# A change to a kernel

A Trainium2 kernel in raw Bass. Each change is traced through the code before it is run; then its result is given, and at the end why.

## The inputs

From the reference program:

~~~python
kernel_name = 'mk_dlrm_tower_d1_rec_r8_42eb0e'
~~~

The reference program's inputs, by name, type and shape:

~~~text
dense_ctx: float32 [512, 16]
ids: int32 [512, 39]
tbl_0: float32 [125000, 16]
tbl_1: float32 [12500, 16]
tbl_2: float32 [1250, 16]
tbl_3: float32 [1000, 16]
tbl_4: float32 [1250, 16]
tbl_5: float32 [1000, 16]
tbl_6: float32 [125000, 16]
tbl_7: float32 [1250, 16]
tbl_8: float32 [1250, 16]
tbl_9: float32 [125000, 16]
tbl_10: float32 [125000, 16]
tbl_11: float32 [12500, 16]
tbl_12: float32 [1250, 16]
tbl_13: float32 [125000, 16]
tbl_14: float32 [1000, 16]
tbl_15: float32 [125000, 16]
tbl_16: float32 [1250, 16]
tbl_17: float32 [1000, 16]
tbl_18: float32 [1250, 16]
tbl_19: float32 [1250, 16]
tbl_20: float32 [1000, 16]
tbl_21: float32 [1250, 16]
tbl_22: float32 [1000, 16]
tbl_23: float32 [125000, 16]
tbl_24: float32 [125000, 16]
tbl_25: float32 [1250, 16]
tbl_26: float32 [1250, 16]
tbl_27: float32 [125000, 16]
tbl_28: float32 [1000, 16]
tbl_29: float32 [125000, 16]
tbl_30: float32 [1250, 16]
tbl_31: float32 [1000, 16]
tbl_32: float32 [1250, 16]
tbl_33: float32 [1000, 16]
tbl_34: float32 [1250, 16]
tbl_35: float32 [125000, 16]
tbl_36: float32 [125000, 16]
tbl_37: float32 [1250, 16]
tbl_38: float32 [1250, 16]
W_top1: float32 [272, 512]
b_top1: float32 [512]
W_top2: float32 [512, 256]
b_top2: float32 [256]
W_top3: float32 [256, 1]
L0_rec_W0: float32 [1, 1521, 128]
L0_rec_W1: float32 [1, 4992, 128]
~~~

## The kernel

This version passes the check below.

~~~python
from contextlib import ExitStack
import concourse.bass as bass
from concourse import mybir
F32 = mybir.dt.float32
BF16 = mybir.dt.bfloat16
F16 = mybir.dt.float16
F32R = mybir.dt.float32r
I32 = mybir.dt.int32
ACT = mybir.ActivationFunctionType
ALU = mybir.AluOpType
B, M, D = 512, 39, 16
H = 128
CH = 128
NCH = B // CH
BB = 32
NB = CH // BB
GB = 8
NG = BB // GB
COLS = BB * D
P3 = 3 * M
NT = 7
ROWS = [P3] * 6 + [2 * M]
DVE_ROUNDS = (1, 3, 5)
ACT_TO = [n - sum(m < n for m in DVE_ROUNDS) for n in range(NT + 1)]
DVE_TO = [n - ACT_TO[n] for n in range(NT + 1)]
DVE_X1_AT = 4
LAG = 2
MO = M + 1
GC = MO * GB
DENSE, F1, F2 = 16, 512, 256
M1, M2 = F1 // 128, F2 // 128
SP = 125
VOCAB = [125000, 12500, 1250, 1000, 1250, 1000, 125000, 1250, 1250, 125000, 125000, 12500, 1250, 125000, 1000, 125000,
         1250, 1000, 1250, 1250, 1000, 1250, 1000, 125000, 125000, 1250, 1250, 125000, 1000, 125000, 1250, 1000, 1250,
         1000, 1250, 125000, 125000, 1250, 1250]
ORDER = [f for v in (1250, 1000) for f in range(M) if VOCAB[f] == v] + [f for f in range(M) if VOCAB[f] > 1250]
SETS = [(0, 8, 10), (8, 8, 10), (16, 9, 8)]
NS = 25
def build_tower(nc, ids, tables, pair_w_a, pair_w_b, touches, select, w1, w_top1, w_dense, b_top1, w_top2, b_top2, w_top3,
                dense_t, ident_b, ident_f, own_row, small_ids, row_ids, small_tables, y):
    with ExitStack() as ctx:
        def sb(name, shape, dt=F32):
            return ctx.enter_context(nc.sbuf_tensor(name, shape, dt))
        def bank(name):
            return ctx.enter_context(nc.psum_tensor(name, [128, 512], F32))
        def sem(name):
            return ctx.enter_context(nc.semaphore(name))
        ids_sb = sb("ids_sb", [128, NCH * M], I32)
        wa = sb("wa", [P3, NT, H])
        wb = sb("wb", [P3, NT, H])
        pair_w = sb("pair_w", [P3, NT, H])
        pair_w_hi = sb("pair_w_hi", [P3, NT, H], F32R)
        pair_w_lo = sb("pair_w_lo", [P3, NT, H], F32R)
        touch = sb("touch", [P3, NT, 2 * M])
        sel = sb("sel", [P3, NT, P3], BF16)
        wt1 = sb("wt1", [128, 2, F1])
        wtd = sb("wtd", [DENSE, F1])
        bt1 = sb("bt1", [128, M1])
        wt2 = sb("wt2", [128, M1, F2])
        bt2 = sb("bt2", [128, M2])
        wt3 = sb("wt3", [128, M2])
        dense_sb = sb("dense_sb", [DENSE, B])
        idb = sb("idb", [128, 128], BF16)
        idf = sb("idf", [128, 128])
        own = sb("own", [128, GB])
        emb = sb("emb", [128, NCH * M * D])
        rest = sb("rest", [128, M * D])
        parts = sb("parts", [128, 3, M, D], BF16)
        x3 = sb("x3", [P3, CH, D], BF16)
        x1h = sb("x1h", [H, COLS])
        x1_hi = sb("x1_hi", [128, 2, NG * H], F32R)
        x1_lo = sb("x1_lo", [128, 2, NG * H], F32R)
        xs_hi = sb("xs_hi", [128, NG, M], F32R)
        xs_lo = sb("xs_lo", [128, NG, M], F32R)
        xblk_hi = sb("xblk_hi", [128, 2, NG, MO, GB], F32R)
        xblk_lo = sb("xblk_lo", [128, 2, NG, MO, GB], F32R)
        z2 = sb("z2", [128, CH])
        h1 = sb("h1", [128, M1, CH])
        h2 = sb("h2", [128, M2, CH])
        y_sb = sb("y_sb", [1, B])
        with ExitStack() as early:
            def sb_early(name, shape, dt=F32):
                return early.enter_context(nc.sbuf_tensor(name, shape, dt))
            small_ids_i = sb_early("small_ids_i", [SP, NS * CH], I32)
            small_ids_h = sb_early("small_ids_h", [SP, NS * CH], F16)
            row_id = sb_early("row_id", [SP, len(SETS), 10])
            tab = [sb_early(f"tab{n}", [SP, w, rows, D]) for n, (_, w, rows) in enumerate(SETS)]
            tab_parts = [sb_early(f"tab_parts{n}", [SP, w, rows, 3, D], BF16) for n, (_, w, rows) in enumerate(SETS)]
            onehot = [sb_early(f"onehot{n}", [SP, rows, w, CH], BF16) for n, (_, w, rows) in enumerate(SETS)]
        prod = sb("prod", [128, NT, COLS])
        prod_hi = sb("prod_hi", [128, 2, NT, COLS], F32R)
        prod_lo = sb("prod_lo", [128, 2, NT, COLS], F32R)
        g_sb = sb("g_sb", [128, MO, CH])
        w1_sb = sb("w1_sb", [128, M, H])
        pair_bank = [bank("pair_bank0"), bank("pair_bank1")]
        turn_bank = bank("turn_bank")
        x1_bank = bank("x1_bank")
        x1_turn_bank = bank("x1_turn_bank")
        g_bank = [bank("g_bank0"), bank("g_bank1")]
        misc_bank = bank("misc_bank")
        look_bank = [pair_bank[0], pair_bank[1], g_bank[0]]
        ids_in = sem("ids_in")
        pair_w_in = sem("pair_w_in")
        row_id_in = sem("row_id_in")
        small_ids_in = [sem(f"small_ids_in{n}") for n in range(len(SETS))]
        tab_in = [sem(f"tab_in{n}") for n in range(len(SETS))]
        small_ids_ok = sem("small_ids_ok")
        tab_hi = sem("tab_hi")
        tab_rest = sem("tab_rest")
        tab_mid = sem("tab_mid")
        tab_lo = sem("tab_lo")
        onehot_done = sem("onehot_done")
        looked_up = sem("looked_up")
        looked_ok = sem("looked_ok")
        small_in = sem("small_in")
        w1_in = sem("w1_in")
        mlp_in = sem("mlp_in")
        gathered = [sem(f"gathered{c}") for c in range(NCH)]
        chunk_in = sem("chunk_in")
        split_hi = sem("split_hi")
        split_left = sem("split_left")
        split_mid = sem("split_mid")
        split_done = sem("split_done")
        turned = sem("turned")
        x3_a = sem("x3_a")
        x3_b = sem("x3_b")
        pair_sel = sem("pair_sel")
        sq_done = sem("sq_done")
        hi_act = sem("hi_act")
        hi_dve = sem("hi_dve")
        lo_done = sem("lo_done")
        pair_w_add = sem("pair_w_add")
        pair_w_sum = sem("pair_w_sum")
        touched = sem("touched")
        pair_w_done = sem("pair_w_done")
        pair_w_split = sem("pair_w_split")
        ones_done = sem("ones_done")
        xt_done = sem("xt_done")
        xs_hi_done = sem("xs_hi_done")
        xs_lo_done = sem("xs_lo_done")
        xblk_done = sem("xblk_done")
        x1_mm = sem("x1_mm")
        x1_kept = sem("x1_kept")
        x1_turned = sem("x1_turned")
        x1_rounded = sem("x1_rounded")
        x1_done = sem("x1_done")
        g_mm = sem("g_mm")
        g_act = sem("g_act")
        g_dve = sem("g_dve")
        z2_mm = sem("z2_mm")
        z2_done = sem("z2_done")
        h1_mm = sem("h1_mm")
        h1_done = sem("h1_done")
        h2_mm = sem("h2_mm")
        h2_done = sem("h2_done")
        y_mm = sem("y_mm")
        mlp_through = sem("mlp_through")
        y_out = sem("y_out")
        def wait(eng, s, value):
            if not isinstance(value, int) or value > 0:
                eng.wait_ge(s, value)
        block = ctx.enter_context(nc.Block())
        @block.sync
        def _(sp):
            def land(c):
                sp.wait_ge(gathered[c], 16 * (M if c else M - NS))
                sp.sem_inc(chunk_in, 1)
            sp.dma_start(ids_sb[:, :], ids).then_inc(ids_in, 16)
            sp.dma_start(row_id[:, :, :], row_ids).then_inc(row_id_in, 16)
            for n, (f0, w, rows) in enumerate(SETS):
                of_set = slice(f0 * CH, (f0 + w) * CH)
                sp.dma_start(small_ids_i[:, of_set], small_ids[:, of_set].to_broadcast([SP, w * CH])).then_inc(small_ids_in[n], 16)
                sp.dma_start(tab[n][:, :, :, :], small_tables[n].rearrange("f (p r) d -> p f (r d)", p=SP)).then_inc(tab_in[n], 16)
            sp.dma_start(wa[:, :, :], pair_w_a).then_inc(pair_w_in, 16)
            sp.dma_start(wb[:, :, :], pair_w_b).then_inc(pair_w_in, 16)
            sp.dma_start(touch[:, :, :], touches).then_inc(pair_w_in, 16)
            sp.dma_start(sel[:, :, :], select).then_inc(small_in, 16)
            sp.dma_start(idb[:, :], ident_b).then_inc(small_in, 16)
            sp.dma_start(idf[:, :], ident_f).then_inc(small_in, 16)
            sp.dma_start(own[:, :], own_row).then_inc(small_in, 16)
            land(0)
            sp.wait_ge(looked_up, len(SETS))
            sp.dma_start(w1_sb[:, :, :], w1.rearrange("(i j) h -> j i h", i=M)).then_inc(w1_in, 16)
            sp.dma_start(wt1[:, :, :], w_top1.rearrange("(k p) n -> p k n", p=128)).then_inc(mlp_in, 16)
            sp.dma_start(wtd[:, :], w_dense).then_inc(mlp_in, 16)
            sp.dma_start(bt1[:, :], b_top1).then_inc(mlp_in, 16)
            sp.dma_start(wt2[:, :, :], w_top2.rearrange("(k p) n -> p k n", p=128)).then_inc(mlp_in, 16)
            sp.dma_start(bt2[:, :], b_top2).then_inc(mlp_in, 16)
            sp.dma_start(wt3[:, :], w_top3).then_inc(mlp_in, 16)
            sp.dma_start(dense_sb[:, :], dense_t).then_inc(mlp_in, 16)
            for c in range(1, NCH):
                land(c)
            sp.wait_ge(mlp_through, NCH + 1)
            sp.dma_start(y, y_sb[:, :]).then_inc(y_out, 16)
            sp.wait_ge(y_out, 16)
        @block.gpsimd
        def _(pool):
            pool.wait_ge(ids_in, 16)
            for c in range(NCH):
                for f in range(0 if c else NS, M):
                    at = (c * M + f) * D
                    pool.indirect_dma_start(
                        out=emb[:, at:at + D], out_offset=None, in_=tables[f],
                        in_offset=bass.IndirectOffsetOnAxis(ap=ids_sb[:, c * M + f:c * M + f + 1], axis=0),
                    ).then_inc(gathered[c], 16)
        @block.tensor
        def _(pe):
            def turn(c):
                pe.wait_ge(split_done, c + 1)
                wait(pe, mlp_through, c)
                for half, to in ((0, turn_bank), (1, misc_bank)):
                    if half:
                        wait(pe, xs_lo_done, NB * c)
                    out = to[0:P3, :].bitcast(BF16).rearrange("p (d b) -> p d b", b=CH)
                    for d in range(D // 2):
                        mm = pe.transpose(out[:, d, :], parts[:, :, :, half * D // 2 + d].rearrange("b q i -> b (q i)"),
                                          idb[:, :])
                    mm.then_inc(turned, 1)
            def select_pair(c, j, t):
                n = NT * (NB * c + j) + t
                wait(pe, sq_done, n - 1)
                pe.matmul(pair_bank[(j * NT + t) % 2][0:ROWS[t], :], sel[:, t, 0:ROWS[t]], x3[:, j * BB:(j + 1) * BB, :],
                          start=True, stop=True).then_inc(pair_sel, 1)
            def turn_x(c, j):
                k = NB * c + j
                wait(pe, xs_lo_done, k)
                for g in range(NG):
                    col = (j * NG + g) * GB
                    mm = pe.matmul(misc_bank[:, g * MO:g * MO + M], x3[:, col:col + GB, :], sel[:, NT - 1, M:2 * M],
                                   start=True, stop=True)
                mm.then_inc(xt_done, 1)
            def layer1(c, j, n):
                k = NB * c + j
                t = n
                pe.wait_ge(lo_done, NT * k + n + 1)
                if n == 0:
                    wait(pe, x1_kept, k)
                p = slice(0, ROWS[t])
                pe.matmul(x1_bank[:, :], pair_w_hi[p, t, :], prod_hi[p, j % 2, t, :], start=(n == 0), stop=False)
                pe.matmul(x1_bank[:, :], pair_w_hi[p, t, :], prod_lo[p, j % 2, t, :], start=False, stop=False)
                mm = pe.matmul(x1_bank[:, :], pair_w_lo[p, t, :], prod_hi[p, j % 2, t, :], start=False, stop=(n == NT - 1))
                if n == NT - 1:
                    mm.then_inc(x1_mm, 1)
            def turn_x1(c, j):
                k = NB * c + j
                pe.wait_ge(x1_kept, k + 1)
                wait(pe, x1_done, k)
                for g in range(NG):
                    mm = pe.transpose(x1_turn_bank[:, g * H:(g + 1) * H], x1h[:, g * 128:(g + 1) * 128], idf[:, :])
                mm.then_inc(x1_turned, 1)
            def contract_d(c, j, g):
                k = NB * c + j
                if g == 0:
                    pe.wait_ge(x1_done, k + 1)
                    pe.wait_ge(xblk_done, k + 1)
                wait(pe, g_dve if g % 2 else g_act, 2 * k + g // 2)
                out = g_bank[g % 2][:, 0:GC]
                units = slice(g * H, (g + 1) * H)
                b_hi, b_lo = (buf[:, j % 2, g, :, :].rearrange("p i b -> p (i b)") for buf in (xblk_hi, xblk_lo))
                pe.matmul(out, x1_hi[:, j % 2, units], b_hi, start=True, stop=False)
                pe.matmul(out, x1_hi[:, j % 2, units], b_lo, start=False, stop=False)
                pe.matmul(out, x1_lo[:, j % 2, units], b_hi, start=False, stop=True).then_inc(g_mm, 1)
            def layer2(c, i0, i1):
                if i0 == 0:
                    pe.wait_ge(g_act, 2 * NB * (c + 1))
                    pe.wait_ge(g_dve, 2 * NB * (c + 1))
                    pe.wait_ge(mlp_through, c + 1)
                for i in range(i0, i1):
                    mm = pe.matmul(turn_bank[:, 0:CH], w1_sb[:, i, :], g_sb[:, i, :], start=(i == 0), stop=(i == M - 1))
                if i1 == M:
                    mm.then_inc(z2_mm, 1)
            def mlp1(c):
                pe.wait_ge(z2_done, c + 1)
                for m in range(M1):
                    out = turn_bank[:, m * CH:(m + 1) * CH]
                    cols = slice(m * 128, (m + 1) * 128)
                    pe.matmul(out, wt1[:, 0, cols], g_sb[:, M, :], start=True, stop=False)
                    pe.matmul(out, wt1[:, 1, cols], z2[:, :], start=False, stop=False)
                    mm = pe.matmul(out, wtd[:, cols], dense_sb[:, bass.ds(c * CH, CH)], start=False, stop=True)
                mm.then_inc(h1_mm, 1)
            def mlp2(c):
                pe.wait_ge(h1_done, M1 * (c + 1))
                for m in range(M2):
                    for k in range(M1):
                        mm = pe.matmul(turn_bank[:, m * CH:(m + 1) * CH], wt2[:, k, m * 128:(m + 1) * 128], h1[:, k, :],
                                       start=(k == 0), stop=(k == M1 - 1))
                mm.then_inc(h2_mm, 1)
            def mlp3(c):
                pe.wait_ge(h2_done, M2 * (c + 1))
                for k in range(M2):
                    mm = pe.matmul(turn_bank[0:1, 0:CH], wt3[:, k:k + 1], h2[:, k, :], start=(k == 0), stop=(k == M2 - 1))
                mm.then_inc(y_mm, 1)
            def later_blocks(c, has_previous):
                for j in range(1, NB):
                    for n in range(NT):
                        select_pair(c, j, n)
                        layer1(c, j - 1, n)
                        if j >= 2 and n == 0:
                            turn_x1(c, j - 2)
                        if j >= 2 and n >= NT - NG + 1:
                            contract_d(c, j - 2, n - (NT - NG + 1))
                    if j >= 2:
                        contract_d(c, j - 2, NG - 1)
                    turn_x(c, j)
                    if has_previous:
                        (None, mlp1, mlp2, mlp3)[j](c - 1)
            for n, (f0, w, rows) in enumerate(SETS):
                pe.wait_ge(onehot_done, n + 1)
                pe.wait_ge(tab_hi, n + 1)
                pe.wait_ge(tab_mid, n + 1)
                pe.wait_ge(tab_lo, n + 1)
                for f in range(w):
                    for r in range(rows):
                        mm = pe.matmul(look_bank[n][:, f * 3 * D:(f + 1) * 3 * D], onehot[n][:, r, f, :],
                                       tab_parts[n][:, f, r, :, :], start=(r == 0), stop=(r == rows - 1))
                mm.then_inc(looked_up, 1)
            pe.wait_ge(small_in, 64)
            pe.wait_ge(looked_ok, len(SETS))
            turn(0)
            pe.wait_ge(pair_w_sum, 1)
            for t in range(NT):
                mm = pe.matmul(x1_turn_bank[0:2 * M, 0:H], touch[0:ROWS[t], t, :], pair_w[0:ROWS[t], t, :],
                               start=(t == 0), stop=(t == NT - 1))
            mm.then_inc(touched, 1)
            pe.wait_ge(x3_a, 1)
            pe.wait_ge(x3_b, 1)
            for t in range(NT):
                select_pair(0, 0, t)
            turn_x(0, 0)
            pe.wait_ge(pair_w_split, 2)
            pe.wait_ge(ones_done, 2)
            later_blocks(0, False)
            pe.wait_ge(w1_in, 16)
            pe.wait_ge(mlp_in, 16 * 7)
            def chunk(c):
                layer1(c - 1, 3, 0)
                layer1(c - 1, 3, 1)
                turn_x1(c - 1, 2)
                for n in range(2, 5):
                    layer1(c - 1, 3, n)
                turn(c)
                for n in range(5, NT):
                    layer1(c - 1, 3, n)
                for g in range(NG):
                    contract_d(c - 1, 2, g)
                    if g == 2:
                        turn_x1(c - 1, 3)
                pe.wait_ge(x3_a, c + 1)
                pe.wait_ge(x3_b, c + 1)
                select_pair(c, 0, 0)
                select_pair(c, 0, 1)
                for g in range(NG):
                    contract_d(c - 1, 3, g)
                    if g == 1:
                        select_pair(c, 0, 2)
                for n in range(4):
                    select_pair(c, 0, n + 3)
                    layer2(c - 1, n * 10, min(n * 10 + 10, M))
                turn_x(c, 0)
                later_blocks(c, True)
            with pe.Fori(1, NCH - 1) as c:
                chunk(c)
            c = NCH - 1
            chunk(c)
            turn_x1(c, 2)
            for n in range(NT):
                layer1(c, 3, n)
                if n >= NT - NG:
                    contract_d(c, 2, n - (NT - NG))
            turn_x1(c, 3)
            for g in range(NG):
                contract_d(c, 3, g)
            layer2(c, 0, M)
            mlp1(c)
            mlp2(c)
            mlp3(c)
        @block.vector
        def _(dve):
            def split_rest(c, f0=0):
                n = (M - f0) * D
                dve.wait_ge(split_hi, c + 1)
                dve.tensor_tensor(rest[:, 0:n], emb[:, bass.ds(c * M * D + f0 * D, n)],
                                  parts[:, 0, f0:M, :].rearrange("b i d -> b (i d)"),
                                  ALU.subtract).then_inc(split_left, 1)
            def split_lo(c, f0=0):
                n = (M - f0) * D
                dve.wait_ge(split_mid, c + 1)
                dve.wait_ge(split_left, c + 1)
                dve.tensor_tensor(parts[:, 2, f0:M, :].rearrange("b i d -> b (i d)"), rest[:, 0:n],
                                  parts[:, 1, f0:M, :].rearrange("b i d -> b (i d)"),
                                  ALU.subtract).then_inc(split_done, 1)
            def one_hot(n):
                f0, w, rows = SETS[n]
                dve.wait_ge(small_ids_ok, n + 1)
                for r in range(rows):
                    last = dve.tensor_scalar(onehot[n][:, r, :, :].rearrange("p w b -> p (w b)"),
                                             small_ids_h[:, f0 * CH:(f0 + w) * CH], row_id[:, n, r:r + 1], None,
                                             ALU.is_equal)
                last.then_inc(onehot_done, 1)
            def table_rest(n):
                dve.wait_ge(tab_hi, n + 1)
                dve.tensor_tensor(tab[n][:, :, :, :], tab[n][:, :, :, :], tab_parts[n][:, :, :, 0, :],
                                  ALU.subtract).then_inc(tab_rest, 1)
            def table_lo(n):
                dve.wait_ge(tab_mid, n + 1)
                dve.tensor_tensor(tab_parts[n][:, :, :, 2, :], tab[n][:, :, :, :], tab_parts[n][:, :, :, 1, :],
                                  ALU.subtract).then_inc(tab_lo, 1)
            def keep_turned(c):
                dve.wait_ge(turned, 2 * c + 1)
                dve.tensor_copy(x3[:, :, 0:D // 2].rearrange("p b d -> p d b"),
                                turn_bank[0:P3, :].bitcast(BF16).rearrange("p (d b) -> p d b", b=CH)).then_inc(x3_a, 1)
            def round_hi(c, j, t):
                k = NB * c + j
                dve.wait_ge(sq_done, NT * k + t + 1)
                wait(dve, x1_mm, k - 1)
                dve.tensor_copy(prod_hi[0:ROWS[t], j % 2, t, :], prod[0:ROWS[t], t, :]).then_inc(hi_dve, 1)
            def take_lo(c, j, t):
                k = NB * c + j
                if t in DVE_ROUNDS:
                    dve.wait_ge(hi_dve, len(DVE_ROUNDS) * k + DVE_TO[t + 1])
                else:
                    dve.wait_ge(hi_act, (NT - len(DVE_ROUNDS)) * k + ACT_TO[t + 1])
                wait(dve, x1_mm, k - 1)
                dve.tensor_tensor(prod_lo[0:ROWS[t], j % 2, t, :], prod[0:ROWS[t], t, :],
                                  prod_hi[0:ROWS[t], j % 2, t, :], ALU.subtract).then_inc(lo_done, 1)
            def tiles(c, j, n0, n1):
                for n in range(n0, n1):
                    if n - 1 in DVE_ROUNDS:
                        round_hi(c, j, n - 1)
                    if n >= LAG:
                        take_lo(c, j, n - LAG)
            def spread(c, j):
                k = NB * c + j
                x_turned = misc_bank[:, 0:NG * MO].rearrange("p (g i) -> p g i", g=NG)[:, :, 0:M]
                dve.wait_ge(xs_hi_done, k + 1)
                dve.tensor_tensor(xs_lo[:, :, :], x_turned, xs_hi[:, :, :], ALU.subtract).then_inc(xs_lo_done, 1)
                wait(dve, g_mm, NG * (k - 1))
                mine = own[:, :].unsqueeze(1).unsqueeze(1).to_broadcast([128, NG, M, GB])
                dve.tensor_tensor(xblk_hi[:, j % 2, :, 0:M, :], xs_hi[:, :, :].unsqueeze(3).to_broadcast([128, NG, M, GB]),
                                  mine, ALU.mult)
                dve.wait_ge(xs_lo_done, k + 1)
                dve.tensor_tensor(xblk_lo[:, j % 2, :, 0:M, :], xs_lo[:, :, :].unsqueeze(3).to_broadcast([128, NG, M, GB]),
                                  mine, ALU.mult).then_inc(xblk_done, 1)
            def take_x1_lo(c, j):
                k = NB * c + j
                dve.wait_ge(x1_rounded, k + 1)
                dve.tensor_tensor(x1_lo[:, j % 2, :], x1_turn_bank[:, :], x1_hi[:, j % 2, :],
                                  ALU.subtract).then_inc(x1_done, 1)
            def keep_g(c, j, g):
                k = NB * c + j
                dve.wait_ge(g_mm, NG * k + g + 1)
                dve.tensor_copy(g_sb[:, :, (j * NG + g) * GB:(j * NG + g + 1) * GB],
                                g_bank[g % 2][:, 0:GC].rearrange("p (i b) -> p i b", b=GB)).then_inc(g_dve, 1)
            def later_blocks(c, has_next=True):
                for j in range(1, NB):
                    tiles(c, j, 0, DVE_X1_AT)
                    if j >= 2:
                        take_x1_lo(c, j - 2)
                    tiles(c, j, DVE_X1_AT, NT)
                    if j >= 2:
                        keep_g(c, j - 2, 1)
                    if j == NB - 1 and has_next:
                        split_rest(c + 1)
                    tiles(c, j, NT, NT + LAG)
                    if j == NB - 1 and has_next:
                        split_lo(c + 1)
                    if j >= 2:
                        keep_g(c, j - 2, 3)
                    spread(c, j)
            dve.wait_ge(row_id_in, 16)
            one_hot(0)
            table_rest(0)
            one_hot(1)
            table_lo(0)
            table_rest(1)
            one_hot(2)
            table_lo(1)
            table_rest(2)
            table_lo(2)
            split_rest(0, NS)
            dve.wait_ge(pair_w_in, 48)
            dve.tensor_tensor(pair_w[:, :, :], wa[:, :, :], wb[:, :, :], ALU.add).then_inc(pair_w_add, 1)
            dve.wait_ge(pair_w_add, 1)
            dve.tensor_scalar(pair_w[:, :, :], pair_w[:, :, :], 0.5, None, ALU.mult).then_inc(pair_w_sum, 1)
            split_lo(0, NS)
            dve.wait_ge(small_in, 64)
            dve.tensor_copy(xblk_hi[:, :, :, M, :].rearrange("p a g b -> p (a g) b"),
                            own[:, :].unsqueeze(1).to_broadcast([128, 2 * NG, GB])).then_inc(ones_done, 1)
            dve.memset(xblk_lo[:, :, :, M, :].rearrange("p a g b -> p (a g) b").bitcast(F32), 0.0).then_inc(ones_done, 1)
            keep_turned(0)
            tiles(0, 0, 0, NT)
            dve.wait_ge(touched, 1)
            dve.tensor_tensor(pair_w[0:2 * M, NT - 1, :], pair_w[0:2 * M, NT - 1, :], x1_turn_bank[0:2 * M, 0:H],
                              ALU.subtract).then_inc(pair_w_done, 1)
            tiles(0, 0, NT, NT + LAG)
            dve.wait_ge(pair_w_split, 1)
            dve.tensor_tensor(pair_w_lo[:, :, :], pair_w[:, :, :], pair_w_hi[:, :, :], ALU.subtract).then_inc(pair_w_split, 1)
            spread(0, 0)
            later_blocks(0)
            def chunk(c, has_next):
                take_x1_lo(c - 1, 2)
                keep_turned(c)
                keep_g(c - 1, 2, 1)
                keep_g(c - 1, 2, 3)
                tiles(c, 0, 0, 2)
                take_x1_lo(c - 1, 3)
                keep_g(c - 1, 3, 1)
                tiles(c, 0, 2, 3)
                keep_g(c - 1, 3, 3)
                tiles(c, 0, 3, NT + LAG)
                spread(c, 0)
                later_blocks(c, has_next)
            with dve.Fori(1, NCH - 1) as c:
                chunk(c, True)
            c = NCH - 1
            chunk(c, False)
            take_x1_lo(c, 2)
            keep_g(c, 2, 1)
            keep_g(c, 2, 3)
            take_x1_lo(c, 3)
            keep_g(c, 3, 1)
            keep_g(c, 3, 3)
        @block.scalar
        def _(act):
            def keep_turned(c):
                act.wait_ge(turned, 2 * c + 2)
                act.activation(x3[:, :, D // 2:D].rearrange("p b d -> p d b"),
                               misc_bank[0:P3, :].bitcast(BF16).rearrange("p (d b) -> p d b", b=CH),
                               ACT.Copy).then_inc(x3_b, 1)
            def split_first(c, f0=0):
                act.wait_ge(chunk_in, c + 1)
                act.activation(parts[:, 0, f0:M, :].rearrange("b i d -> b (i d)"),
                               emb[:, bass.ds(c * M * D + f0 * D, (M - f0) * D)], ACT.Copy).then_inc(split_hi, 1)
            def split_second(c, f0=0):
                act.wait_ge(split_left, c + 1)
                act.activation(parts[:, 1, f0:M, :].rearrange("b i d -> b (i d)"), rest[:, 0:(M - f0) * D],
                               ACT.Copy).then_inc(split_mid, 1)
            def square(c, j, t):
                n = NT * (NB * c + j) + t
                act.wait_ge(pair_sel, n + 1)
                wait(act, lo_done, n + 1 - NT)
                act.activation(prod[0:ROWS[t], t, :], pair_bank[(j * NT + t) % 2][0:ROWS[t], :],
                               ACT.Square).then_inc(sq_done, 1)
            def round_hi(c, j, t):
                k = NB * c + j
                act.wait_ge(sq_done, NT * k + t + 1)
                wait(act, x1_mm, k - 1)
                act.activation(prod_hi[0:ROWS[t], j % 2, t, :], prod[0:ROWS[t], t, :], ACT.Copy).then_inc(hi_act, 1)
            def tiles(c, j, n0, n1):
                for n in range(n0, n1):
                    if n < NT:
                        square(c, j, n)
                    if n >= 1 and n - 1 not in DVE_ROUNDS:
                        round_hi(c, j, n - 1)
            def keep_x1h(c, j):
                k = NB * c + j
                act.wait_ge(x1_mm, k + 1)
                wait(act, x1_turned, k)
                act.activation(x1h[:, :], x1_bank[:, :], ACT.Copy).then_inc(x1_kept, 1)
            def keep_x1(c, j):
                k = NB * c + j
                act.wait_ge(x1_turned, k + 1)
                wait(act, g_mm, NG * (k - 1))
                act.activation(x1_hi[:, j % 2, :], x1_turn_bank[:, :], ACT.Copy).then_inc(x1_rounded, 1)
            def round_xs(c, j):
                k = NB * c + j
                act.wait_ge(xt_done, k + 1)
                wait(act, xblk_done, k)
                act.activation(xs_hi[:, :, :], misc_bank[:, 0:NG * MO].rearrange("p (g i) -> p g i", g=NG)[:, :, 0:M],
                               ACT.Copy).then_inc(xs_hi_done, 1)
            def keep_g(c, j, g):
                k = NB * c + j
                act.wait_ge(g_mm, NG * k + g + 1)
                act.activation(g_sb[:, :, (j * NG + g) * GB:(j * NG + g + 1) * GB],
                               g_bank[g % 2][:, 0:GC].rearrange("p (i b) -> p i b", b=GB), ACT.Copy).then_inc(g_act, 1)
            def keep_z2(c):
                act.wait_ge(z2_mm, c + 1)
                act.activation(z2[:, :], turn_bank[:, 0:CH], ACT.Copy).then_inc(z2_done, 1)
            def relu1(c):
                act.wait_ge(h1_mm, c + 1)
                for m in range(M1):
                    act.activation(h1[:, m, :], turn_bank[:, m * CH:(m + 1) * CH], ACT.Relu,
                                   bias=bt1[:, m:m + 1]).then_inc(h1_done, 1)
            def relu2(c):
                act.wait_ge(h2_mm, c + 1)
                for m in range(M2):
                    act.activation(h2[:, m, :], turn_bank[:, m * CH:(m + 1) * CH], ACT.Relu,
                                   bias=bt2[:, m:m + 1]).then_inc(h2_done, 1)
            def keep_y(c):
                act.wait_ge(y_mm, c + 1)
                act.activation(y_sb[:, bass.ds(c * CH, CH)], turn_bank[0:1, 0:CH], ACT.Copy).then_inc(mlp_through, 1)
            def later_blocks(c, has_previous, has_next=True):
                for j in range(1, NB):
                    tiles(c, j, 0, 3)
                    if j >= 2:
                        keep_x1(c, j - 2)
                    if has_previous and j >= 2:
                        (relu1, relu2)[j - 2](c - 1)
                    tiles(c, j, 3, 4)
                    if j == NB - 1 and has_next:
                        split_first(c + 1)
                    tiles(c, j, 4, 6)
                    if j >= 2:
                        keep_g(c, j - 2, 0)
                    tiles(c, j, 6, NT + 1)
                    keep_x1h(c, j - 1)
                    if j >= 2:
                        keep_g(c, j - 2, 2)
                    if j == NB - 1 and has_next:
                        split_second(c + 1)
                    round_xs(c, j)
                if has_previous:
                    keep_y(c - 1)
            act.sem_inc(mlp_through, 1)
            for n, (f0, w, rows) in enumerate(SETS):
                act.wait_ge(small_ids_in[n], 16)
                act.activation(small_ids_h[:, f0 * CH:(f0 + w) * CH], small_ids_i[:, f0 * CH:(f0 + w) * CH],
                               ACT.Copy).then_inc(small_ids_ok, 1)
                act.wait_ge(tab_in[n], 16)
                act.activation(tab_parts[n][:, :, :, 0, :], tab[n][:, :, :, :], ACT.Copy).then_inc(tab_hi, 1)
                if n:
                    act.wait_ge(tab_rest, n)
                    act.activation(tab_parts[n - 1][:, :, :, 1, :], tab[n - 1][:, :, :, :], ACT.Copy).then_inc(tab_mid, 1)
            n = len(SETS) - 1
            act.wait_ge(tab_rest, n + 1)
            act.activation(tab_parts[n][:, :, :, 1, :], tab[n][:, :, :, :], ACT.Copy).then_inc(tab_mid, 1)
            split_first(0, NS)
            split_second(0, NS)
            for n, (f0, w, rows) in enumerate(SETS):
                act.wait_ge(looked_up, n + 1)
                act.activation(parts[:, :, f0:f0 + w, :],
                               look_bank[n][:, 0:w * 3 * D].rearrange("b (f q d) -> b q f d", q=3, d=D),
                               ACT.Copy).then_inc(looked_ok, 1)
            keep_turned(0)
            tiles(0, 0, 0, NT + 1)
            round_xs(0, 0)
            act.wait_ge(pair_w_done, 1)
            act.activation(pair_w_hi[:, :, :], pair_w[:, :, :], ACT.Copy).then_inc(pair_w_split, 1)
            later_blocks(0, False)
            act.wait_ge(mlp_in, 16 * 7)
            def chunk(c, has_next):
                keep_x1(c - 1, 2)
                keep_turned(c)
                keep_x1h(c - 1, 3)
                keep_g(c - 1, 2, 0)
                keep_g(c - 1, 2, 2)
                keep_x1(c - 1, 3)
                tiles(c, 0, 0, 2)
                keep_g(c - 1, 3, 0)
                tiles(c, 0, 2, 3)
                keep_g(c - 1, 3, 2)
                tiles(c, 0, 3, NT + 1)
                keep_z2(c - 1)
                round_xs(c, 0)
                later_blocks(c, True, has_next)
            with act.Fori(1, NCH - 1) as c:
                chunk(c, True)
            c = NCH - 1
            chunk(c, False)
            keep_x1(c, 2)
            keep_g(c, 2, 0)
            keep_g(c, 2, 2)
            keep_x1h(c, 3)
            keep_x1(c, 3)
            keep_g(c, 3, 0)
            keep_g(c, 3, 2)
            keep_z2(c)
            relu1(c)
            relu2(c)
            keep_y(c)
def kernel(**inputs):
    import ml_dtypes
    import numpy as np
    import concourse.bacc as bacc
    from concourse.bass_utils import run_bass_kernel_spmd
    nc = bacc.Bacc("TRN2", target_bir_lowering=False, num_devices=1)
    arrays, args = {}, []
    def give(name, a):
        arrays[name] = np.ascontiguousarray(a)
        args.append(nc.dram_tensor(name, arrays[name].shape, mybir.dt.from_np(arrays[name].dtype),
                                   kind="ExternalInput").ap())
        return args.pop()
    x = {n: np.asarray(a) for n, a in inputs.items()}
    by_field = x["ids"][:, ORDER]
    ids = give("ids", by_field.reshape(NCH, CH, M).transpose(1, 0, 2).reshape(CH, NCH * M))
    tables = [give(f"tbl_{f}", x[f"tbl_{f}"]) for f in ORDER]
    small_tables = [give(f"small_{n}", np.stack([x[f"tbl_{f}"] for f in ORDER[f0:f0 + w]]))
                    for n, (f0, w, _) in enumerate(SETS)]
    small_ids = give("small_ids", by_field[:CH, :NS].T.reshape(1, NS * CH))
    row_ids = np.zeros((SP, len(SETS), 10), np.float32)
    for n, (_, _, rows) in enumerate(SETS):
        row_ids[:, n, :rows] = np.arange(SP * rows).reshape(SP, rows)
    row_ids = give("row_ids", row_ids)
    shifts = [s + 1 for s in range(19)] + [0]
    order = np.zeros((2, NT, P3), np.int64)
    touches = np.zeros((NT, P3, 2, M), np.float32)
    select = np.zeros((3, M, NT, P3), np.float32)
    fields = np.arange(M)
    at = np.array(ORDER)
    for slot, shift in enumerate(shifts):
        t, r = divmod(slot, 3)
        other = (fields + shift) % M
        order[0, t, r * M:(r + 1) * M] = at[fields] * M + at[other]
        order[1, t, r * M:(r + 1) * M] = at[other] * M + at[fields]
        select[:, fields, t, r * M + fields] = 1.0
        select[:, other, t, r * M + fields] = 1.0
        if shift:
            touches[t, r * M + fields, 1, fields] = 1.0
            touches[t, r * M + fields, 1, other] = 1.0
    w0 = x["L0_rec_W0"][0]
    pair_w_a = give("pair_w_a", w0[order[0]].transpose(1, 0, 2))
    pair_w_b = give("pair_w_b", w0[order[1]].transpose(1, 0, 2))
    sel = give("select", select.reshape(P3, NT, P3).astype(ml_dtypes.bfloat16))
    touches = give("touches", touches.reshape(NT, P3, 2 * M).transpose(1, 0, 2))
    w1 = give("w1", x["L0_rec_W1"][0].reshape(M, H, H)[ORDER].reshape(M * H, H))
    w_top1 = give("w_top1", x["W_top1"][:2 * H])
    w_dense = give("w_dense", x["W_top1"][2 * H:])
    b_top1 = give("b_top1", x["b_top1"].reshape(M1, 128).T)
    w_top2 = give("w_top2", x["W_top2"])
    b_top2 = give("b_top2", x["b_top2"].reshape(M2, 128).T)
    w_top3 = give("w_top3", x["W_top3"].reshape(M2, 128).T)
    dense_t = give("dense_t", x["dense_ctx"].T)
    ident_f = give("ident_f", np.eye(128, dtype=np.float32))
    ident_b = give("ident_b", np.eye(128, dtype=ml_dtypes.bfloat16))
    own_row = give("own_row", np.repeat(np.eye(GB, dtype=np.float32), D, axis=0))
    y = nc.dram_tensor("y", (1, B), F32, kind="ExternalOutput").ap()
    build_tower(nc, ids, tables, pair_w_a, pair_w_b, touches, sel, w1, w_top1, w_dense, b_top1, w_top2, b_top2, w_top3,
                dense_t, ident_b, ident_f, own_row, small_ids, row_ids, small_tables, y)
    result = run_bass_kernel_spmd(nc, [arrays], core_ids=[0])
    return np.asarray(result.results[0]["y"]).reshape(B, 1)
~~~

## The check

Each version is built for the chip and then run in the instruction-level simulator with its race detector on. The run must end, and the outputs must be finite and agree with the reference within bounds. A version can fail by a data race, a semaphore race, a deadlock, NaN or inf, wrong values, a read of memory that it has not written, or a refusal by the build. The simulator fills memory that was never written with NaN and refuses most reads of bytes that still belong to an earlier tile.

## Change 1, to the kernel above

~~~diff
--- before.py
+++ after.py
@@ -27,6 +27,7 @@
 LAG = 2
 MO = M + 1
 GC = MO * GB
+SPREAD = 16 * GB
 DENSE, F1, F2 = 16, 512, 256
 M1, M2 = F1 // 128, F2 // 128
 SP = 125
@@ -70,10 +71,8 @@
         x1h = sb("x1h", [H, COLS])
         x1_hi = sb("x1_hi", [128, 2, NG * H], F32R)
         x1_lo = sb("x1_lo", [128, 2, NG * H], F32R)
-        xs_hi = sb("xs_hi", [128, NG, M], F32R)
-        xs_lo = sb("xs_lo", [128, NG, M], F32R)
-        xblk_hi = sb("xblk_hi", [128, 2, NG, MO, GB], F32R)
-        xblk_lo = sb("xblk_lo", [128, 2, NG, MO, GB], F32R)
+        xs = sb("xs", [128, 2, NG, M], F32R)
+        xblk = sb("xblk", [128, 2, 2, NG, GB, MO], F32R)
         z2 = sb("z2", [128, CH])
         h1 = sb("h1", [128, M1, CH])
         h2 = sb("h2", [128, M2, CH])
@@ -138,6 +137,7 @@
         xt_done = sem("xt_done")
         xs_hi_done = sem("xs_hi_done")
         xs_lo_done = sem("xs_lo_done")
+        xblk_zero = sem("xblk_zero")
         xblk_done = sem("xblk_done")
         x1_mm = sem("x1_mm")
         x1_kept = sem("x1_kept")
@@ -159,12 +159,20 @@
         def wait(eng, s, value):
             if not isinstance(value, int) or value > 0:
                 eng.wait_ge(s, value)
+        def land(eng, c):
+            eng.wait_ge(gathered[c], 16 * (M if c else M - NS))
+            eng.sem_inc(chunk_in, 1)
         block = ctx.enter_context(nc.Block())
         @block.sync
         def _(sp):
-            def land(c):
-                sp.wait_ge(gathered[c], 16 * (M if c else M - NS))
-                sp.sem_inc(chunk_in, 1)
+            def spread(c, j):
+                k = NB * c + j
+                sp.wait_ge(xs_lo_done, k + 1)
+                wait(sp, g_mm, NG * (k - 1))
+                for b in range(GB):
+                    rows = slice(b * D, (b + 1) * D)
+                    sp.dma_start(xblk[rows, j % 2, :, :, b, 0:M].rearrange("p q g i -> p (q g) i").bitcast(F32),
+                                 xs[rows, :, :, :].rearrange("p q g i -> p (q g) i").bitcast(F32)).then_inc(xblk_done, 16)
             sp.dma_start(ids_sb[:, :], ids).then_inc(ids_in, 16)
             sp.dma_start(row_id[:, :, :], row_ids).then_inc(row_id_in, 16)
             for n, (f0, w, rows) in enumerate(SETS):
@@ -178,7 +186,7 @@
             sp.dma_start(idb[:, :], ident_b).then_inc(small_in, 16)
             sp.dma_start(idf[:, :], ident_f).then_inc(small_in, 16)
             sp.dma_start(own[:, :], own_row).then_inc(small_in, 16)
-            land(0)
+            land(sp, 0)
             sp.wait_ge(looked_up, len(SETS))
             sp.dma_start(w1_sb[:, :, :], w1.rearrange("(i j) h -> j i h", i=M)).then_inc(w1_in, 16)
             sp.dma_start(wt1[:, :, :], w_top1.rearrange("(k p) n -> p k n", p=128)).then_inc(mlp_in, 16)
@@ -188,8 +196,14 @@
             sp.dma_start(bt2[:, :], b_top2).then_inc(mlp_in, 16)
             sp.dma_start(wt3[:, :], w_top3).then_inc(mlp_in, 16)
             sp.dma_start(dense_sb[:, :], dense_t).then_inc(mlp_in, 16)
-            for c in range(1, NCH):
-                land(c)
+            sp.wait_ge(xblk_zero, 1)
+            spread(0, 0)
+            land(sp, 1)
+            for j in range(1, NB):
+                spread(0, j)
+            with sp.Fori(1, NCH) as c:
+                for j in range(NB):
+                    spread(c, j)
             sp.wait_ge(mlp_through, NCH + 1)
             sp.dma_start(y, y_sb[:, :]).then_inc(y_out, 16)
             sp.wait_ge(y_out, 16)
@@ -203,6 +217,8 @@
                         out=emb[:, at:at + D], out_offset=None, in_=tables[f],
                         in_offset=bass.IndirectOffsetOnAxis(ap=ids_sb[:, c * M + f:c * M + f + 1], axis=0),
                     ).then_inc(gathered[c], 16)
+                if c >= 2:
+                    land(pool, c)
         @block.tensor
         def _(pe):
             def turn(c):
@@ -252,11 +268,11 @@
                 k = NB * c + j
                 if g == 0:
                     pe.wait_ge(x1_done, k + 1)
-                    pe.wait_ge(xblk_done, k + 1)
+                    pe.wait_ge(xblk_done, SPREAD * (k + 1))
                 wait(pe, g_dve if g % 2 else g_act, 2 * k + g // 2)
                 out = g_bank[g % 2][:, 0:GC]
                 units = slice(g * H, (g + 1) * H)
-                b_hi, b_lo = (buf[:, j % 2, g, :, :].rearrange("p i b -> p (i b)") for buf in (xblk_hi, xblk_lo))
+                b_hi, b_lo = (xblk[:, j % 2, q, g, :, :].rearrange("p b i -> p (b i)") for q in range(2))
                 pe.matmul(out, x1_hi[:, j % 2, units], b_hi, start=True, stop=False)
                 pe.matmul(out, x1_hi[:, j % 2, units], b_lo, start=False, stop=False)
                 pe.matmul(out, x1_lo[:, j % 2, units], b_hi, start=False, stop=True).then_inc(g_mm, 1)
@@ -328,7 +344,7 @@
                 select_pair(0, 0, t)
             turn_x(0, 0)
             pe.wait_ge(pair_w_split, 2)
-            pe.wait_ge(ones_done, 2)
+            pe.wait_ge(ones_done, 1)
             later_blocks(0, False)
             pe.wait_ge(w1_in, 16)
             pe.wait_ge(mlp_in, 16 * 7)
@@ -429,18 +445,11 @@
                         round_hi(c, j, n - 1)
                     if n >= LAG:
                         take_lo(c, j, n - LAG)
-            def spread(c, j):
-                k = NB * c + j
-                x_turned = misc_bank[:, 0:NG * MO].rearrange("p (g i) -> p g i", g=NG)[:, :, 0:M]
+            def take_xs_lo(c, j):
+                k = NB * c + j
                 dve.wait_ge(xs_hi_done, k + 1)
-                dve.tensor_tensor(xs_lo[:, :, :], x_turned, xs_hi[:, :, :], ALU.subtract).then_inc(xs_lo_done, 1)
-                wait(dve, g_mm, NG * (k - 1))
-                mine = own[:, :].unsqueeze(1).unsqueeze(1).to_broadcast([128, NG, M, GB])
-                dve.tensor_tensor(xblk_hi[:, j % 2, :, 0:M, :], xs_hi[:, :, :].unsqueeze(3).to_broadcast([128, NG, M, GB]),
-                                  mine, ALU.mult)
-                dve.wait_ge(xs_lo_done, k + 1)
-                dve.tensor_tensor(xblk_lo[:, j % 2, :, 0:M, :], xs_lo[:, :, :].unsqueeze(3).to_broadcast([128, NG, M, GB]),
-                                  mine, ALU.mult).then_inc(xblk_done, 1)
+                dve.tensor_tensor(xs[:, 1, :, :], misc_bank[:, 0:NG * MO].rearrange("p (g i) -> p g i", g=NG)[:, :, 0:M],
+                                  xs[:, 0, :, :], ALU.subtract).then_inc(xs_lo_done, 1)
             def take_x1_lo(c, j):
                 k = NB * c + j
                 dve.wait_ge(x1_rounded, k + 1)
@@ -450,7 +459,7 @@
                 k = NB * c + j
                 dve.wait_ge(g_mm, NG * k + g + 1)
                 dve.tensor_copy(g_sb[:, :, (j * NG + g) * GB:(j * NG + g + 1) * GB],
-                                g_bank[g % 2][:, 0:GC].rearrange("p (i b) -> p i b", b=GB)).then_inc(g_dve, 1)
+                                g_bank[g % 2][:, 0:GC].rearrange("p (b i) -> p i b", b=GB)).then_inc(g_dve, 1)
             def later_blocks(c, has_next=True):
                 for j in range(1, NB):
                     tiles(c, j, 0, DVE_X1_AT)
@@ -466,7 +475,8 @@
                         split_lo(c + 1)
                     if j >= 2:
                         keep_g(c, j - 2, 3)
-                    spread(c, j)
+                    take_xs_lo(c, j)
+            dve.memset(xblk[:, :, :, :, :, :].rearrange("p a q g b i -> p (a q g b i)").bitcast(F32), 0.0).then_inc(xblk_zero, 1)
             dve.wait_ge(row_id_in, 16)
             one_hot(0)
             table_rest(0)
@@ -484,9 +494,9 @@
             dve.tensor_scalar(pair_w[:, :, :], pair_w[:, :, :], 0.5, None, ALU.mult).then_inc(pair_w_sum, 1)
             split_lo(0, NS)
             dve.wait_ge(small_in, 64)
-            dve.tensor_copy(xblk_hi[:, :, :, M, :].rearrange("p a g b -> p (a g) b"),
-                            own[:, :].unsqueeze(1).to_broadcast([128, 2 * NG, GB])).then_inc(ones_done, 1)
-            dve.memset(xblk_lo[:, :, :, M, :].rearrange("p a g b -> p (a g) b").bitcast(F32), 0.0).then_inc(ones_done, 1)
+            dve.wait_ge(xblk_zero, 1)
+            dve.tensor_copy(xblk[:, :, 0, :, :, M],
+                            own[:, :].unsqueeze(1).unsqueeze(1).to_broadcast([128, 2, NG, GB])).then_inc(ones_done, 1)
             keep_turned(0)
             tiles(0, 0, 0, NT)
             dve.wait_ge(touched, 1)
@@ -495,7 +505,7 @@
             tiles(0, 0, NT, NT + LAG)
             dve.wait_ge(pair_w_split, 1)
             dve.tensor_tensor(pair_w_lo[:, :, :], pair_w[:, :, :], pair_w_hi[:, :, :], ALU.subtract).then_inc(pair_w_split, 1)
-            spread(0, 0)
+            take_xs_lo(0, 0)
             later_blocks(0)
             def chunk(c, has_next):
                 take_x1_lo(c - 1, 2)
@@ -508,7 +518,7 @@
                 tiles(c, 0, 2, 3)
                 keep_g(c - 1, 3, 3)
                 tiles(c, 0, 3, NT + LAG)
-                spread(c, 0)
+                take_xs_lo(c, 0)
                 later_blocks(c, has_next)
             with dve.Fori(1, NCH - 1) as c:
                 chunk(c, True)
@@ -565,14 +575,14 @@
             def round_xs(c, j):
                 k = NB * c + j
                 act.wait_ge(xt_done, k + 1)
-                wait(act, xblk_done, k)
-                act.activation(xs_hi[:, :, :], misc_bank[:, 0:NG * MO].rearrange("p (g i) -> p g i", g=NG)[:, :, 0:M],
+                wait(act, xblk_done, SPREAD * k)
+                act.activation(xs[:, 0, :, :], misc_bank[:, 0:NG * MO].rearrange("p (g i) -> p g i", g=NG)[:, :, 0:M],
                                ACT.Copy).then_inc(xs_hi_done, 1)
             def keep_g(c, j, g):
                 k = NB * c + j
                 act.wait_ge(g_mm, NG * k + g + 1)
                 act.activation(g_sb[:, :, (j * NG + g) * GB:(j * NG + g + 1) * GB],
-                               g_bank[g % 2][:, 0:GC].rearrange("p (i b) -> p i b", b=GB), ACT.Copy).then_inc(g_act, 1)
+                               g_bank[g % 2][:, 0:GC].rearrange("p (b i) -> p i b", b=GB), ACT.Copy).then_inc(g_act, 1)
             def keep_z2(c):
                 act.wait_ge(z2_mm, c + 1)
                 act.activation(z2[:, :], turn_bank[:, 0:CH], ACT.Copy).then_inc(z2_done, 1)
~~~

### Trace

1. The diff, hunk by hunk.
- `SPREAD = 16 * GB` = 128.
- `xs_hi`/`xs_lo` become `xs[128, 2, NG, M]`; `xblk_hi`/`xblk_lo` become `xblk[128, 2, 2, NG, GB, MO]`, with b outside i.
- New semaphore `xblk_zero`.
- `land` moves to the outer scope and takes an engine.
- SP gains `spread`: eight DMAs `xs` -> `xblk`, each adding 16 to `xblk_done`.
- SP now runs `land(sp, 0)`, `spread(0, 0)`, `land(sp, 1)`, then the other spreads, in a `Fori(1, NCH)` for later chunks.
- Pool runs `land(pool, c)` for c = 2 and 3.
- PE waits on `SPREAD * (k + 1)`, takes its operand from `xblk`, and waits `ones_done` 1.
- DVE loses its spread, keeps `take_xs_lo`, zeroes `xblk`, and writes the ones column.
- ACT waits `SPREAD * k`; both `keep_g` functions read `(b i)`.

2. Space. Old blocks: 2 x (2·4·40·8·4) = 20480 bytes per partition; new: 2·2·4·8·40·4 = 20480. Old `xs`: 2 x 624 bytes; new: 1248. No growth.

3. Layout. `xblk[rows, j % 2, :, :, b, 0:M]` has q step 4·8·40 = 1280 and g step 320, so q and g merge into 8 with step 320; i is a contiguous run of 39. The source has q step 156 and g step 39, so it also merges into 8 x 39. Shapes agree at [16, 8, 39]. Both sides are bitcast to F32, so no cast is asked of an SP DMA, which the Trainium skill allows only on the GpSimd queue. Partitions sit in dim 0 on both sides. The matmul operand `(b i)` is 320 contiguous elements, equal to `GC`. The output column is b·40 + i, and `keep_g` reads `"p (b i) -> p i b"`. The values match: row block b of `xblk` holds x only at its own b, with zeros elsewhere, as the product with `own` gave.

4. Who writes `xblk` before the first read? The DVE memset covers all 5120 elements and increments `xblk_zero`. SP waits `xblk_zero` 1 before `spread(0, 0)`. DVE itself waits `xblk_zero` 1 before the ones column. That column, index M, is disjoint from the DMA columns 0:M. PE waits `ones_done` 1, and there is now one increment. The lo half's column M stays zero, as before. Closed.

5. Can `xblk_done` be met by a mixture of spreads, since eight DMAs share it? For k = 0 the total is 128. ACT `round_xs` for k = 1 waits `SPREAD * 1`; only then can `xs_hi_done` reach 2, then `xs_lo_done` 2, which SP `spread` k = 1 awaits. So no DMA of spread 1 is issued until all eight of spread 0 have landed. The same chain holds at k = 7 (wait 896 before issue, 1024 after) and k = 15 (1920, 2048). PE's wait for 128·(k+1) therefore means all of spread k, despite out-of-order DMA completion. Closed.

6. Is `xblk[j % 2]` overwritten under a reader? Spread k waits `g_mm` at NG·(k−1), the end of contraction k−2, which used that half. At k = 2 the value is 4; at k = 5 it is 16. `xs[:, 0]` is rewritten only after `xblk_done` 128k. `xs[:, 1]` follows through `xs_hi_done`. Closed.

7. Deadlock? `spread(0, 2)` needs `g_mm` 4; PE issues `contract_d(0, 0, *)` in the j = 2 pass before `turn_x(0, 2)`. ACT's `round_xs(0, 3)` then finds `xblk_done` 384. `spread(1, 0)`, k = 4, needs 12, contraction 2, which runs in `chunk(1)` before `turn_x(1, 0)`. `spread(1, 1)` needs 16, contraction 3, also before that `turn_x`. `land(sp, 1)` needs only gathers that Pool issues unconditionally, and ACT needs its signal at j = 3 of chunk 0, after `spread(0, 0)`. SP's loop covers c = 1, 2, 3, and with chunk 0's four spreads that makes 16 in all. No cycle.

8. Now `chunk_in`. Its reader is ACT: `act.wait_ge(chunk_in, c + 1)`, so 1, 2, 3, 4 for chunks 0 to 3. Before the change all four increments were on SP in order, each after its own `gathered[c]`, so value v meant the first v chunks had landed. Now increments 0 and 1 come from SP, and 2 and 3 from Pool. Does anything order SP's second against Pool's first?
- SP: `land(sp, 0)`, `looked_up` 3, eight DMA issues, `xblk_zero`, then `spread(0, 0)` waits `xs_lo_done` 1, and only then `gathered[1]` and the increment.
- Pool: it waits `ids_in`, issues 14 + 39 + 39 gathers, waits `gathered[2]` >= 624 and increments.

Pool's path has no wait on `chunk_in`, on `gathered[1]`, or on anything SP or ACT does after the first load. Conversely SP waits on nothing that Pool's increment must follow.

9. Does completion of `gathered[2]` imply `gathered[1]`, and so order the two? The gathers share a queue, but the Trainium skill warns that DMA completion is not FIFO per issuing engine. Even if the data had landed, SP's increment also depends on `xs_lo_done`, and could come after Pool's.

10. Consequence. In one order `chunk_in` goes 1 (SP), 2 (SP), 3 (Pool), 4 (Pool). In another it goes 1 (SP), 2 (Pool, chunk 2), 3 (SP or Pool). ACT's wait for 2 in `split_first(1)`, in chunk 0 at j = 3, can be met by either increment. If Pool's meets it, ACT reads `emb` of chunk 1 with no chain to `gathered[1]`. The wait for 1 is exposed too, since Pool's increments are not ordered after `land(sp, 0)`. Could another ACT wait supply the missing chain? ACT at j = 3 has passed `xblk_done`, and so comes after `spread(0, 0)`. `spread(0, 1)` follows `land(sp, 1)` on SP, and ACT's `round_xs(0, 2)` waits 256, so by then `land(sp, 1)` has run. That gives ACT a path to chunk 1's data through `xblk_done`, so the `emb` data race for chunk 1 is closed by SP order.

11. That corrects step 10 in part: the data of chunk 1 is ordered by that side path. For chunk 2, ACT waits 3: SP's two have run, so a third must be Pool's first, and Pool's own order separates its two. The wait for 1 at `split_first(0, NS)` has no such side path: Pool's `land(pool, 2)` is unordered with SP's first increment. Likewise the wait for 2 can be satisfied by Pool's increment. The semaphore remains incremented by two unordered engines.

12. Two other places: `gathered[c]` has one queue and a full-count wait; `mlp_through` is ACT only. Both are clean.

13. Weighing. The spread hand-off holds in layout, initial writes, counts and progress. The fault is `chunk_in`: increments from SP and Pool with no order between them, and ACT's waits for 1 and 2 can be met by different ones on some schedules. A late gather of chunk 0 would also expose `emb`, but the semaphore itself is the first thing to be flagged. The forecast is a semaphore race.

Verdict before the run: it fails with a semaphore race (chance of passing: 10 in 100).

### Result

The version failed with a semaphore race.

~~~text
SemaphoreRace: Pool (I-469) increments semaphore 124:chunk_in from 2 to 3 and is not ordered after Activation (I-2811)'s wait for it >= 1, which can be met by SP (I-68) (incremented it to 1) and also by this update: on hardware the wait may pass after either.
~~~

## Trying a fix

Step 8 found it: Pool (I-469) is `land(pool, 2)`, SP (I-68) `land(sp, 0)`, Activation (I-2811) the wait of `split_first(0, NS)` for `chunk_in` >= 1. Let Pool's increments follow both of SP's; a wait before `land(pool, c)` supplies that and keeps `land` where the change put it.

~~~diff
--- before.py
+++ after.py
@@ -219,4 +219,5 @@
                     ).then_inc(gathered[c], 16)
                 if c >= 2:
+                    pool.wait_ge(chunk_in, c)
                     land(pool, c)
         @block.tensor
~~~

Pool's first increment now follows SP's first two, which are all that the waits for 1 and 2 count, and its second follows by program order. The new wait could only deadlock if `land(sp, 1)` needed later gathers; it needs `gathered[1]`, issued earlier, and `spread(0, 0)`, which needs only chunk 0. A fault in the spread hand-off that this race hid remains the main risk, though its counts close. Chance of passing: 86 in 100.

The patched version passed the check.

The run confirms that the one added wait removes the race and that nothing behind it fails the check; the patched version was not run on a chip. The patch cures the fault and keeps the change whole. What it gives up is freedom on Pool: chunk 3's gathers, issued after `land(pool, 2)`, are now also held until SP has run `land(sp, 1)`.

## Why change 1 failed

`act.wait_ge(chunk_in, c + 1)` needs value v to mean that the first v chunks have landed. Before the change SP alone incremented `chunk_in`, in chunk order, so program order gave that meaning. An increment that a wait does not count is safe when it is ordered after the wait, or after the increments that the wait counted. SP's second increment meets this; Pool's first met neither condition, and with the added wait it meets the second.

Harm on a chip is unclear. The Trainium skill says that all 16 engines post for a SWDGE DMA and that each increment lands after that engine's earlier writes, which suggests that chunk 0 has landed when Pool's wait passes. It also tells authors to rely on each DMA's own completion semaphore.

The trace in hindsight. Step 8 decided it, by finding SP's and Pool's increments unordered. Step 10 named the wait for 1, the one in the message.

Step 11 is false for a chip at "the wait for 2 can be satisfied by Pool's increment": ACT has passed `xblk_done` 256 by then, and `spread(0, 1)` follows `land(sp, 1)`, so both SP increments have already run and the count is 2 without Pool. Step 13 repeats the claim with "waits for 1 and 2", and step 10's "can be met by either increment" is false for the same reason.

Step 9's "completion is not FIFO per issuing engine" is a rule stated for HWDGE queues; these gathers are SWDGE, where all 16 engines post, so step 13's late gather of chunk 0 is unproven.

Step 10's missing chain for chunk 1 was rightly withdrawn by its side path. The patched version keeps the new `xblk` layout and the DMA spread and passes, consistent with steps 2 to 7.

To carry over. When increments of a counting semaphore come from more than one engine, check for each wait on it that every increment it does not count is ordered after the wait or after the increments that it counts.
